# A change to a kernel

A Trainium2 kernel in raw Bass. Each change is traced through the code before it is run; then its result is given, and at the end why.

## The inputs

The reference program's inputs, by name, type and shape:

~~~text
L0_attn_a_x: float32 [2, 2048, 256]
L0_attn_a_gamma: float32 [256]
L0_attn_a_w_qkva: float32 [768, 256]
L0_attn_b_W_q: float32 [256, 1024]
L0_attn_b_W_k: float32 [256, 1024]
L0_attn_b_W_v: float32 [256, 1024]
L0_attn_b_W_o: float32 [1024, 256]
L0_ffn_W1: float32 [1024, 256]
L0_ffn_b1: float32 [1024]
L0_ffn_W2: float32 [256, 1024]
L0_ffn_b2: float32 [256]
~~~

## The kernel

This version passes the check below. Parts that the changes do not touch are left out, as marked.

~~~python
import concourse.bass as bass
from concourse import mybir
from contextlib import ExitStack
FP32 = mybir.dt.float32
FP32R = mybir.dt.float32r
ALU = mybir.AluOpType
ACT = mybir.ActivationFunctionType
START = 1
P = 128
B, T, D = 2, 2048, 256
DC = D // P
BLK = 512
CH = BLK // P
NBLK = T // BLK
TILES = T // P
FF = 1024
FC = FF // P
H, DK = 16, 64
PAIRS = H // 2
SUB = 2 * P
NSUB = T // SUB
GP = 4
UNITS = NSUB * 4
QKVA = 3 * D
LN_EPS = 1e-5
RMS_EPS = 1e-12
def hybrid_kernel(nc, x_d, gamma_d, wqkva_d, wq_d, wk_d, wv_d, wo_d, w1_d, b1_d, w2_d, b2_d, out_d):
# ... lines 28 to 31 left out
    with outer:
        def sbuf(stack, name, shape, dtype=FP32):
            return stack.enter_context(nc.sbuf_tensor(name, shape, dtype))
        def semaphores(stack):
            used = []
            @stack.callback
            def _():
                with nc.Block() as block:
                    @block.gpsimd
                    def _(pool):
                        nums = sorted(s.num for s in used)
                        starts = [n for n in nums if n - 1 not in nums]
                        ends = [n + 1 for n in nums if n + 1 not in nums]
                        for first, end in zip(starts, ends):
                            pool.sem_clear(range(first, end))
                for s in used:
                    nc.release_semaphore(s)
            def sem(name):
                used.append(nc.alloc_semaphore(name))
                return used[-1]
# ... lines 52 to 55 left out
        ident = sbuf(outer, "ident", [P, P])
        wv_hi = sbuf(outer, "wv_hi", [P, DC, H * DK], FP32R)
        wv_lo = sbuf(outer, "wv_lo", [P, DC, H * DK], FP32R)
# ... lines 59 to 73 left out
        bank = [outer.enter_context(nc.psum_tensor(f"bank{i}", [P, BLK], FP32)) for i in range(8)]
        w1t_dram = nc.dram_tensor("w1t_scratch", (P, DC * FF), FP32, kind="Internal").ap()
        w2t_dram = nc.dram_tensor("w2t_scratch", (P, FC * D), FP32, kind="Internal").ap()
        wqk_dram = [nc.dram_tensor(f"wqk_{part}_scratch", (P, PAIRS, 2, DC * P), FP32, kind="Internal").ap()
                    for part in ("hi", "lo")]
        def start_counts(eng, *semaphores_of_eng):
            for s in semaphores_of_eng:
                for one in (s if isinstance(s, list) else [s]):
                    eng.sem_inc(one, START)
        def rows(b, i, c=0, n=1):
            return xres[:, bass.ds((i * CH + (b * TILES + c)) * D, n * D)]
        class LayerNorm:
# ... lines 86 to 97 left out
            def dve_statistics(self, dve, b, i, n):
                for c in range(CH):
                    nc.vector.bn_stats(ln_stats[:, b, c, :], rows(b, i, c)).then_inc(self.stats_done[b], 1)
                dve.wait_ge(self.stats_done[b], START + (n + 1) * CH)
                nc.vector.memset(ln_filler[:, :], 0.0)
                for c in range(CH):
                    nc.vector.bn_aggr(ln_moments[:, b, c, :], ln_stats[:, b, c, :]).then_inc(self.moments_done[b], 1)
            def pool_rstd(self, pool, b, n):
                pool.wait_ge(self.moments_done[b], START + (n + 1) * CH)
# ... lines 107 to 154 left out
        with ExitStack() as st:
# ... lines 156 to 188 left out
            XB, KV, AB, QB, YB = (0, 1), (2, 3), 4, 5, (6, 7)
            WAB, SUMB = (2, 3, 4), 6
            WT = 2 * DC * FF // BLK
# ... lines 192 to 296 left out
                def project(b, i, h):
                    if h == 0:
                        pe.wait_ge(ln.low_done[b], START + (i + 1) * DC)
                    other = 1 - b
                    for what, dst, part, ready in (("kv", KV[h], 1, kv_ready), ("a", AB, 2, a_ready), ("q", QB, 0, q_ready)):
                        if what == "kv":
                            pe.wait_ge(scan_done[other], START + (i + b) * DC - (DC - 1 - h if b else 0))
                        elif h:
                            pe.wait_ge((gate_done if what == "a" else y_done)[b], START + i * DC + 1)
                        else:
                            pe.wait_ge((gate_done if what == "a" else y_done)[other], START + (i + b) * DC)
                        for k in range(DC):
                            cols = slice(part * D + h * P, part * D + (h + 1) * P)
                            last = pe_split_product(bank[dst][:, :], wa_hi[:, k, cols], wa_lo[:, k, cols],
                                                    ln.xhi[:, b, k, :], ln.xlo[:, b, k, :], k, DC - 1)
                        last.then_inc(ready[b], 1)
# ... lines 313 to 482 left out
        def feed_forward(tag, stage, w1t, w2t, final):
            with ExitStack() as st:
# ... lines 485 to 496 left out
                XB, HB, OB = (0, 1), (2, 3), ((4, 5), (6, 7))
                LAG = 2
# ... lines 499 to 557 left out
                def _(pool):
                    start_counts(pool, b2_added)
                    def iteration(i, first, last):
                        for b in range(B):
                            if not (last and final):
                                ln.pool_rstd(pool, b, n0 + i + 1)
                            pool.wait_ge(ln.normalised[b], START + (n0 + i + 1) * CH)
                            nc.gpsimd.tensor_tensor(rows(b, i, 0, CH).rearrange("p (n d) -> p n d", d=D),
                                                    rows(b, i, 0, CH).rearrange("p (n d) -> p n d", d=D),
                                                    b2_sb[:, None, :].to_broadcast([P, CH, D]),
                                                    ALU.add).then_inc(b2_added[b], 1)
                            if first and not final:
                                for m in range(4):
                                    pool.wait_ge(raw_high, b * 4 + m + 1)
                                    nc.gpsimd.tensor_tensor(split_view(ring_lo, m), raw_view(m),
                                                            split_view(ring_hi, m).bitcast(FP32),
                                                            ALU.subtract).then_inc(raw_low, 1)
                    steps(iteration, lambda: None)(pool)
# ... lines 576 to 629 left out
                    def high(b, i, f):
                        act.wait_ge(gelu_done, START + i * (2 * FC) + b * FC + f + 1)
                        nc.scalar.copy(hid_hi[:, b, f, :], hidden[:, f % 4, :]).then_inc(hhigh_done, 1)
# ... lines 633 to 700 left out
        with ExitStack() as st:
            sem, sems = semaphores(st)
            causal = sbuf(st, "causal", [P, P])
            qt = sbuf(st, "qt", [P, PAIRS, B, 2, P])
            kt = sbuf(st, "kt", [P, PAIRS, B, 2, P])
            v_all = sbuf(st, "v_all", [P, 2, B, H * DK])
            krow = sbuf(st, "krow", [P, 2, 2, 4, P])
            urow = sbuf(st, "urow", [P, 2, 4, P])
            sc_a = sbuf(st, "sc_a", [P, 4, 4, P])
            sc_b = ln.xn[:, :, :, :].rearrange("p b c d -> p (b c d)").rearrange("p (k m t) -> p k m t", k=4, m=4)
            ut = sbuf(st, "ut", [P, 2, 4, P])
            o_sum = sbuf(st, "o_sum", [P, 2, 2, BLK])
            ot_hi = sbuf(st, "ot_hi", [P, 2, 4, P], FP32R)
            ot_lo = sbuf(st, "ot_lo", [P, 2, 4, P], FP32R)
            state = sbuf(st, "state", [P, 2, 2, 4, P])
# ... lines 716 to 719 left out
            u_ready, ut_done, os_done = sem("C_u"), sem("C_ut"), sem("C_os")
            d_ready, d_added = sem("C_d"), sem("C_da")
            o_ready, o_added, o_high, o_low = sem("C_o"), sem("C_oa"), sem("C_oh"), sem("C_ol")
            urow_ready, urow_done = sem("C_urp"), sem("C_urow")
            krow_ready, krow_done = sem("C_krp"), sem("C_krow")
            out_ready, x_added = sem("C_out"), sem("C_xadd")
            SB, CB = (0, 1, 2, 3), (4, 5, 6, 7)
            QKB = (SB[0], CB[0], SB[1], CB[1], CB[2], SB[2], CB[3], SB[3])
            VB = (SB[0], CB[0], SB[1], CB[1])
            XB = ((SB[0], CB[0]), (SB[1], CB[1]))
            n0 = 2 * NBLK
            LAST_STATE = UNITS - 2
            block = st.enter_context(nc.Block())
            def unit_of(j):
                return j // 4, j // 2 % 2, j % 2
            def norm_after(j):
                return j // 8 + 1 if j % 8 == 5 else None
            def qk_set(j):
                if j % 4 == 0:
                    return j // 2 + 1 if j < UNITS else None
                return (j + 1) // 2 if j % 4 == 3 and j + 1 < UNITS else None
            def v_set(j):
                if j % 4 == 1:
                    return j // 4 * 2 + 1
                return j // 4 * 2 + 2 if j % 4 == 2 and j + 2 < UNITS else None
            def half(h):
                return slice(h * DK, (h + 1) * DK)
            @block.sync
            def _(sp):
                for s in range(1, 2 * NSUB):
                    for pp in range(GP):
                        sp.wait_ge(qk_ready, 8 * (s - 1) + 2 * pp + 2)
                        p, cols = s % 2 * GP + pp, slice(pp * BLK, (pp + 1) * BLK)
                        for part, ring in ((0, ring_hi), (1, ring_lo)):
                            sp.dma_start(ring[:, cols].bitcast(FP32),
                                         wqk_dram[part][:, p, :, :].rearrange("p x c -> p (x c)"))\
                                .then_inc(slot_loaded[pp], 16)
                sp.wait_ge(v_ready, 4 * 2 * NSUB)
                sp.dma_start(wv_hi[:, :, :].rearrange("p a b -> p (a b)").bitcast(FP32), w1t_dram).then_inc(tern_loaded, 16)
                sp.dma_start(wv_lo[:, :, :].rearrange("p a b -> p (a b)").bitcast(FP32), w2t_dram).then_inc(tern_loaded, 16)
                for pp in range(GP):
                    sp.wait_ge(slot_loaded[pp], 32 * (2 * NSUB - 1))
                sp.wait_ge(tern_loaded, 32)
            @block.gpsimd
            def _(pool):
                nc.gpsimd.memset(state[:, :, :, :, :], 0.0).then_inc(state_zero, 1)
                nc.gpsimd.memset(causal[:, :], 1.0).then_inc(mask_zero, 1)
                pool.wait_ge(mask_zero, 1)
                nc.gpsimd.affine_select(out=causal[:, :], in_=causal[:, :], compare_op=ALU.is_ge, fill=0.0,
                                        base=0, pattern=[[1, P]], channel_multiplier=-1).then_inc(masks_done, 1)
                for j in range(UNITS + 1):
                    if j:
                        for g in range(2):
                            pool.wait_ge(o_high, 2 * (j - 1) + g + 1)
                            nc.gpsimd.tensor_tensor(ot_lo[:, g, :, :].rearrange("p m t -> p (m t)"), o_sum[:, (j - 1) % 2, g, :],
                                                    ot_hi[:, g, :, :].rearrange("p m t -> p (m t)").bitcast(FP32),
                                                    ALU.subtract).then_inc(o_low, 1)
                    if norm_after(j + 1):
                        for b in range(B):
                            ln.pool_rstd(pool, b, n0 + norm_after(j + 1))
            @block.tensor
            def _(pe):
                def project(s, banks_free):
                    n, hf = s // 2, s % 2
                    pe.wait_ge(ln.low_done[1], START + (n0 + n // 2 + 1) * DC)
                    for pp in range(GP):
                        if s:
                            pe.wait_ge(slot_loaded[pp], 32 * s)
                        for x, part in ((0, 1), (1, 0)):
                            banks_free(2 * pp + x)
                            dst = bank[QKB[2 * pp + x]][:, :].rearrange("p (b t) -> p b t", b=B)
                            for k in range(DC):
                                at = ((pp * 2 + part) * DC + k) * P
                                tok = slice(n % 2 * SUB, (n % 2 + 1) * SUB)
                                last = pe_split_product(dst, ring_hi[:, at:at + P], ring_lo[:, at:at + P],
                                                        ln.xhi[:, :, k, tok], ln.xlo[:, :, k, tok], k, DC - 1)
                            last.then_inc(qk_ready, 1)
                def values(s, banks, banks_free):
                    n, c = s // 2, s % 2
                    for b in range(B):
                        pe.wait_ge(ln.low_done[b], START + (n0 + n // 2 + 1) * DC)
                    for m in range(4):
                        b, part = m // 2, m % 2
                        banks_free(m)
                        tok = slice((n % 2 * 2 + c) * P, (n % 2 * 2 + c + 1) * P)
                        cols = slice(part * BLK, (part + 1) * BLK)
                        dst = bank[banks[m]][:, :]
                        for k in range(DC):
                            x_hi, x_lo = ln.xhi[:, b, k, tok], ln.xlo[:, b, k, tok]
                            nc.tensor.matmul(dst, x_hi, wv_hi[:, k, cols], start=(k == 0), stop=False)
                            nc.tensor.matmul(dst, x_hi, wv_lo[:, k, cols], start=False, stop=False)
                            last = nc.tensor.matmul(dst, x_lo, wv_hi[:, k, cols], start=False, stop=(k == DC - 1))
                        last.then_inc(v_ready, 1)
                def scores_of(j, keys, banks_free, ready):
                    n, c, hf = unit_of(j)
                    for g in range(2):
                        for m in range(4):
                            p, b = hf * GP + g * 2 + m // 2, m % 2
                            for h in range(2):
                                if m == 0:
                                    banks_free(2 * g + h)
                                last = nc.tensor.matmul(bank[SB[2 * g + h]][:, m * P:(m + 1) * P], keys(g, m, h),
                                                        qt[half(h), p, b, c, :], start=True, stop=True)
                                if m == 3:
                                    last.then_inc(ready, 1)
                def by_state(j):
                    n, c, hf = unit_of(j)
# ... lines 827 to 832 left out
                def u_by_scores(j):
                    for g in range(2):
                        pe.wait_ge(a_masked, 4 * j + 2 * g + 2)
                        for m in range(4):
                            for h in range(2):
                                last = nc.tensor.matmul(bank[CB[2 * g + h]][half(h), m * P:(m + 1) * P], krow[:, j % 2, g, m, half(h)],
                                                        sc_a[:, 2 * g + h, m, :], start=False, stop=True, skip_group_check=True)
                                if m == 3:
                                    last.then_inc(u_ready, 1)
                def state_change(j):
                    n, c, hf = unit_of(j)
                    for g in range(2):
                        pe.wait_ge(b_masked, 4 * j + g + 1)
                        pe.wait_ge(urow_done, 2 * j + g + 1)
                        for m in range(4):
                            p, b = hf * GP + g * 2 + m // 2, m % 2
                            for h in range(2):
                                k, u = krow[:, j % 2, g, m, half(h)], urow[:, g, m, half(h)]
                                v = v_all[:, c, b, p * P + h * DK:p * P + (h + 1) * DK]
                                dst = bank[SB[g]]
                                nc.tensor.matmul(dst[half(h), m * P + h * DK:m * P + (h + 1) * DK], k, k,
                                                 start=(m == 0), stop=True, skip_group_check=True)
                            for h in range(2):
                                k, u = krow[:, j % 2, g, m, half(h)], urow[:, g, m, half(h)]
                                v = v_all[:, c, b, p * P + h * DK:p * P + (h + 1) * DK]
                                last = nc.tensor.matmul(dst[half(h), m * P + (1 - h) * DK:m * P + (2 - h) * DK], u, v,
                                                        start=False, stop=True, skip_group_check=True)
                        last.then_inc(d_ready, 1)
                def o_by_scores(j):
                    n, c, hf = unit_of(j)
                    pe.wait_ge(v_done, 4 * (2 * n + c + 1))
                    pe.wait_ge(b_masked, 4 * (j + 1))
                    for g in range(2):
# ... lines 866 to 869 left out
                                                        v_all[:, c, b, p * P + h * DK:p * P + (h + 1) * DK],
                                                        sc_b[:, 2 * g + h, m, :], start=(m == 0), stop=True, skip_group_check=True)
                        last.then_inc(o_ready, 1)
                def transposes(src, banks, ready):
                    for g in range(2):
                        for m in range(4):
                            last = nc.tensor.transpose(bank[banks[g]][:, m * P:(m + 1) * P], src(g, m), ident[:, :])
                        last.then_inc(ready, 1)
                def out_product(j, to):
                    n, c, hf = unit_of(j)
                    for b in range(B):
                        for g in range(2):
                            pe.wait_ge(o_low, 2 * j + g + 1)
                            for e in range(2):
                                p, m = hf * GP + g * 2 + e, 2 * e + b
                                dst = bank[to][:, b * D:(b + 1) * D]
                                w = [x[:, p * D:(p + 1) * D] for x in (wo_hi, wo_lo)]
                                first, done = g == 0 and e == 0, g == 1 and e == 1
                                nc.tensor.matmul(dst, ot_hi[:, g, m, :], w[0], start=first, stop=False)
                                nc.tensor.matmul(dst, ot_hi[:, g, m, :], w[1], start=False, stop=False)
                                last = nc.tensor.matmul(dst, ot_lo[:, g, m, :], w[0], start=False, stop=done)
                    last.then_inc(out_ready, 1)
                def k_rows(j, banks):
                    n, c, hf = unit_of(j)
                    transposes(lambda g, m: kt[:, hf * GP + g * 2 + m // 2, m % 2, c, :], banks, krow_ready)
                def between(j):
                    if j >= 1:
                        def s_free(x):
                            if x < 2 and j - 1 < LAST_STATE:
                                pe.wait_ge(d_added, 2 * (j - 1) + x + 1)
                            elif x >= 2:
                                pe.wait_ge(o_added, 2 * (j - 1) + x - 1)
                    else:
                        def s_free(x):
                            pass
                    def free(bank_of):
                        if bank_of in CB:
                            if j < UNITS:
                                pe.wait_ge(os_done, 4 * j + CB.index(bank_of) + 1)
                        else:
                            s_free(SB.index(bank_of))
                    if qk_set(j) is not None:
                        s = qk_set(j)
                        project(s, lambda x: free(QKB[x]))
                        if j < LAST_STATE:
                            pe.wait_ge(ut_done, 4 * (j + 1))
                            pe.wait_ge(qk_done, 8 * s + 2)
                            transposes(lambda g, m: ut[:, g, m, :], (SB[0], CB[0]), urow_ready)
                        pe.wait_ge(qk_done, 8 * s + 3)
                        if j:
                            out_product(j - 1, SB[1])
                        pe.wait_ge(qk_done, 8 * (s + 1))
                        k_rows(j + 1, (CB[2], CB[3]))
                    else:
                        if v_set(j) is not None:
                            values(v_set(j), VB, lambda x: free(VB[x]))
                        if norm_after(j):
                            pe.wait_ge(v_done, 4 * (v_set(j) + 1) - 2)
                            ln.pe_transpose(pe, 0, n0 + norm_after(j), XB[0])
                            pe.wait_ge(v_done, 4 * (v_set(j) + 1))
                            ln.pe_transpose(pe, 1, n0 + norm_after(j), XB[1])
                        for x in (*SB[2:], *CB):
                            free(x)
                        if j < LAST_STATE:
                            pe.wait_ge(ut_done, 4 * (j + 1))
                            transposes(lambda g, m: ut[:, g, m, :], (SB[2], SB[3]), urow_ready)
                        if j:
                            out_product(j - 1, CB[2])
                        if v_set(j) is not None:
                            pe.wait_ge(v_done, 4 * (v_set(j) + 1))
                        if norm_after(j):
                            for b in range(B):
                                pe.wait_ge(ln.low_done[b], START + (n0 + norm_after(j) + 1) * DC)
                        if j + 1 < UNITS:
                            k_rows(j + 1, (CB[1], CB[3]))
                pe.wait_ge(state_zero, 1)
                values(0, (SB[3], CB[3], SB[2], CB[2]), lambda x: None)
                project(0, lambda x: pe.wait_ge(v_done, {4: 4, 5: 3, 6: 2, 7: 1}.get(x, 0)) if x >= 4 else None)
                pe.wait_ge(qk_done, 8)
                k_rows(0, (CB[2], CB[3]))
                for j in range(UNITS + 1):
                    if j < UNITS:
                        n, c, hf = unit_of(j)
                        pe.wait_ge(qk_done, 8 * (2 * n + hf + 1))
                        if j:
                            if j - 1 < LAST_STATE:
                                pe.wait_ge(urow_done, 2 * j)
                            if j > 1:
                                pe.wait_ge(x_added, j - 1)
                        scores_of(j, lambda g, m, h: kt[half(h), hf * GP + g * 2 + m // 2, m % 2, c, :], lambda x: None, a_ready)
                        pe.wait_ge(krow_done, 2 * (j + 1))
                        if j > 1:
                            pe.wait_ge(d_added, 2 * (j - 1))
                        by_state(j)
                    if j:
                        pe.wait_ge(ut_done, 4 * j)
                        scores_of(j - 1, lambda g, m, h: ut[half(h), g, m, :],
                                  lambda x: pe.wait_ge(a_masked, 4 * j + x + 1) if j < UNITS else None, b_ready)
                    if j < UNITS:
                        u_by_scores(j)
                    if j:
                        if j - 1 < LAST_STATE:
                            state_change(j - 1)
# ... lines 973 to 975 left out
            def _(act):
                def store_qk(s, x):
                    act.wait_ge(qk_ready, 8 * s + x + 1)
                    to = (kt, qt)[x % 2]
                    nc.scalar.copy(to[:, s % 2 * GP + x // 2, :, :, :].rearrange("p b c t -> p (b c t)"),
                                   bank[QKB[x]][:, :]).then_inc(qk_done, 1)
                def store_v(s, banks, m):
                    act.wait_ge(v_ready, 4 * s + m + 1)
                    nc.scalar.copy(v_all[:, s % 2, m // 2, m % 2 * BLK:(m % 2 + 1) * BLK], bank[banks[m]][:, :])\
                        .then_inc(v_done, 1)
                def high(j, g):
                    act.wait_ge(o_added, 2 * j + g + 1)
                    nc.scalar.copy(ot_hi[:, g, :, :].rearrange("p m t -> p (m t)"), o_sum[:, j % 2, g, :]).then_inc(o_high, 1)
                def store_rows(to, banks, ready, done, count):
                    for g in range(2):
                        act.wait_ge(ready, count + g + 1)
                        nc.scalar.copy(to(g), bank[banks[g]][:, :]).then_inc(done, 1)
                def store_k_rows(j, banks):
                    store_rows(lambda g: krow[:, j % 2, g, :, :].rearrange("p m t -> p (m t)"), banks, krow_ready, krow_done, 2 * j)
                for m in range(4):
                    store_v(0, (SB[3], CB[3], SB[2], CB[2]), m)
                for x in range(8):
                    store_qk(0, x)
                store_k_rows(0, (CB[2], CB[3]))
                for j in range(UNITS + 1):
                    if j < UNITS:
                        for x in range(4):
                            g, h = x // 2, x % 2
                            act.wait_ge(u_ready, 4 * j + x + 1)
                            nc.scalar.copy(ut[half(h), g, :, :].rearrange("p m t -> p (m t)"), bank[CB[x]][half(h), :])\
                                .then_inc(ut_done, 1)
                        for x in range(4):
                            g, h = x // 2, x % 2
                            nc.scalar.copy(o_sum[half(1 - h), j % 2, g, :], bank[CB[x]][half(1 - h), :]).then_inc(os_done, 1)
                    if qk_set(j) is not None:
                        for x in range(8):
                            store_qk(qk_set(j), x)
                            if j and x < 2:
                                high(j - 1, x)
                        if j < LAST_STATE:
                            store_rows(lambda g: urow[:, g, :, :].rearrange("p m t -> p (m t)"), (SB[0], CB[0]),
                                       urow_ready, urow_done, 2 * j)
                        store_k_rows(j + 1, (CB[2], CB[3]))
                    else:
                        for m in range(4):
                            if v_set(j) is not None:
                                store_v(v_set(j), VB, m)
                            if m < 2:
                                high(j - 1, m)
                        if norm_after(j):
                            for b in range(B):
                                ln.act_high(act, b, n0 + norm_after(j), XB[b])
                        if j < LAST_STATE:
                            store_rows(lambda g: urow[:, g, :, :].rearrange("p m t -> p (m t)"), (SB[2], SB[3]),
                                       urow_ready, urow_done, 2 * j)
                        if j + 1 < UNITS:
                            store_k_rows(j + 1, (CB[1], CB[3]))
            @block.vector
            def _(dve):
                def mask_scores(j, to, ready, masked):
                    for x in range(4):
                        dve.wait_ge(ready, 4 * j + x + 1)
                        nc.vector.tensor_tensor(to[:, x, :, :], bank[SB[x]][:, :].rearrange("p (m t) -> p m t", m=4),
                                                causal[:, None, :].to_broadcast([P, 4, P]), ALU.mult).then_inc(masked, 1)
                dve.wait_ge(masks_done, 1)
                dve.wait_ge(state_zero, 1)
                for j in range(UNITS + 1):
                    if j < UNITS:
                        mask_scores(j, sc_a, a_ready, a_masked)
                    if j:
                        n, c, hf = unit_of(j - 1)
                        mask_scores(j - 1, sc_b, b_ready, b_masked)
                        for g in range(2 if j - 1 < LAST_STATE else 0):
                            dve.wait_ge(d_ready, 2 * (j - 1) + g + 1)
                            dst = state[:, hf, g, :, :].rearrange("p m t -> p (m t)")
                            nc.vector.tensor_tensor(dst, bank[SB[g]][:, :], dst, ALU.add).then_inc(d_added, 1)
                        for g in range(2):
                            dve.wait_ge(o_ready, 2 * (j - 1) + g + 1)
                            dve.wait_ge(os_done, 4 * (j - 1) + 2 * g + 2)
                            dst = o_sum[:, (j - 1) % 2, g, :]
                            nc.vector.tensor_tensor(dst, bank[SB[2 + g]][:, :], dst, ALU.add).then_inc(o_added, 1)
                    if norm_after(j):
                        for b in range(B):
                            dve.wait_ge(ln.rstd_done[b], START + n0 + norm_after(j) + 1)
                            ln.dve_normalise(dve, b, norm_after(j) % NBLK, n0 + norm_after(j), ln_rstd)
                        for b in range(B):
                            ln.dve_low(dve, b, n0 + norm_after(j), XB[b])
                    if norm_after(j + 1):
                        if norm_after(j + 1) == NBLK:
                            dve.wait_ge(x_added, 8)
                        for b in range(B):
                            ln.dve_statistics(dve, b, norm_after(j + 1) % NBLK, n0 + norm_after(j + 1))
                    if j:
# ... lines 1069 to 1072 left out
                        if j > 1:
                            dve.wait_ge(x_added, j - 1)
                        nc.vector.tensor_tensor(rows_of, bank[to][:, :].rearrange("p (b d) -> p b d", b=B), rows_of,
                                                ALU.add).then_inc(x_added, 1)
        feed_forward("D", 3, w1t_again, w2t_again, True)
_INS = ["L0_attn_a_x", "L0_attn_a_gamma", "L0_attn_a_w_qkva", "L0_attn_b_W_q", "L0_attn_b_W_k", "L0_attn_b_W_v",
        "L0_attn_b_W_o", "L0_ffn_W1", "L0_ffn_b1", "L0_ffn_W2", "L0_ffn_b2"]
_OUTS = [((B, T, D), "float32")]
def kernel(**inputs):
# ... lines 1082 to 1087 left out
    for name in _INS:
        a = _np.ascontiguousarray(inputs[name])
        arrays[f"in_{name}_dram"] = a
        args.append(nc.dram_tensor(f"in_{name}_dram", a.shape, _mybir.dt.from_np(a.dtype), kind="ExternalInput").ap())
    for i, (shape, dtype) in enumerate(_OUTS):
        dt = _mybir.dt.from_np(_np.dtype(dtype))
        args.append(nc.dram_tensor(f"out_{i}_dram", shape, dt, kind="ExternalOutput").ap())
# ... lines 1095 to 1099 left out
~~~

## The check

Each version is built for the chip and then run in the instruction-level simulator with its race detector on. The run must end, and the outputs must be finite and agree with the reference within bounds. A version can fail by a data race, a semaphore race, a deadlock, NaN or inf, wrong values, a read of memory that it has not written, or a refusal by the build. The simulator fills memory that was never written with NaN and refuses most reads of bytes that still belong to an earlier tile.

## Change 1, to the kernel above

~~~diff
--- before.py
+++ after.py
@@ -76,6 +76,7 @@
         w2t_dram = nc.dram_tensor("w2t_scratch", (P, FC * D), FP32, kind="Internal").ap()
         wqk_dram = [nc.dram_tensor(f"wqk_{part}_scratch", (P, PAIRS, 2, DC * P), FP32, kind="Internal").ap()
                     for part in ("hi", "lo")]
+        rows_dram = {x: nc.dram_tensor(f"{x}_rows_scratch", (P, 4, 8 * 32), FP32, kind="Internal").ap() for x in ("k", "u")}
         def start_counts(eng, *semaphores_of_eng):
             for s in semaphores_of_eng:
                 for one in (s if isinstance(s, list) else [s]):
@@ -706,9 +707,12 @@
             v_all = sbuf(st, "v_all", [P, 2, B, H * DK])
             krow = sbuf(st, "krow", [P, 2, 2, 4, P])
             urow = sbuf(st, "urow", [P, 2, 4, P])
+            k32 = sbuf(st, "k32", [P, 4, 2, 4, 32])
             sc_a = sbuf(st, "sc_a", [P, 4, 4, P])
             sc_b = ln.xn[:, :, :, :].rearrange("p b c d -> p (b c d)").rearrange("p (k m t) -> p k m t", k=4, m=4)
             ut = sbuf(st, "ut", [P, 2, 4, P])
+            turned = sc_a[:, 0:2, :, :].rearrange("p a m t -> p (a m t)").rearrange("p (t g m d) -> p t g m d", t=4, g=2, m=4)
+            landed = sc_a[:, 2:4, :, :].rearrange("p a m t -> p (a m t)").rearrange("p (r g m d) -> p r g m d", r=4, g=2, m=4)
             o_sum = sbuf(st, "o_sum", [P, 2, 2, BLK])
             ot_hi = sbuf(st, "ot_hi", [P, 2, 4, P], FP32R)
             ot_lo = sbuf(st, "ot_lo", [P, 2, 4, P], FP32R)
@@ -720,8 +724,8 @@
             u_ready, ut_done, os_done = sem("C_u"), sem("C_ut"), sem("C_os")
             d_ready, d_added = sem("C_d"), sem("C_da")
             o_ready, o_added, o_high, o_low = sem("C_o"), sem("C_oa"), sem("C_oh"), sem("C_ol")
-            urow_ready, urow_done = sem("C_urp"), sem("C_urow")
-            krow_ready, krow_done = sem("C_krp"), sem("C_krow")
+            u_turned, u_saved, u_landed, urow_done = sem("C_uturned"), sem("C_usaved"), sem("C_uland"), sem("C_urow")
+            k_turned, k_saved, k_landed, krow_done = sem("C_kturned"), sem("C_ksaved"), sem("C_kland"), sem("C_krow")
             out_ready, x_added = sem("C_out"), sem("C_xadd")
             SB, CB = (0, 1, 2, 3), (4, 5, 6, 7)
             QKB = (SB[0], CB[0], SB[1], CB[1], CB[2], SB[2], CB[3], SB[3])
@@ -744,22 +748,51 @@
                 return j // 4 * 2 + 2 if j % 4 == 2 and j + 2 < UNITS else None
             def half(h):
                 return slice(h * DK, (h + 1) * DK)
+            def ring_of(ring, x, pp, pairs=1):
+                return ring[:, :].rearrange("p (n x c) -> p n x c", n=GP, x=2)[:, pp:pp + pairs, x, :]
             @block.sync
             def _(sp):
-                for s in range(1, 2 * NSUB):
-                    for pp in range(GP):
-                        sp.wait_ge(qk_ready, 8 * (s - 1) + 2 * pp + 2)
-                        p, cols = s % 2 * GP + pp, slice(pp * BLK, (pp + 1) * BLK)
+                def move(scratch, turned_tile, landed_tile, saved, landing, count):
+                    sp.dma_start(scratch, turned_tile.rearrange("p t g m d -> p t (g m d)")).then_inc(saved, 16)
+                    sp.wait_ge(saved, 16 * (count + 1))
+                    for t in range(4):
+                        sp.dma_start(landed_tile[t * 32:(t + 1) * 32, :, :, :, :].rearrange("p r g m d -> p r (g m d)"),
+                                     scratch.rearrange("(r p) t c -> t p r c", r=4)[t]).then_inc(landing, 16)
+                def move_k(j):
+                    sp.wait_ge(k_turned, 2 * (j + 1))
+                    move(rows_dram["k"], k32[:, :, :, :, :], k32[:, :, :, :, :], k_saved, k_landed, j)
+                def move_u(j):
+                    sp.wait_ge(u_turned, 2 * (j + 1))
+                    move(rows_dram["u"], turned, landed, u_saved, u_landed, j)
+                def load_weights(s, x):
+                    for pp in range(0, GP, 2):
+                        sp.wait_ge(qk_ready, 8 * (s - 1) + GP * (1 - x) + pp + 2)
+                        pair = slice(s % 2 * GP + pp, s % 2 * GP + pp + 2)
                         for part, ring in ((0, ring_hi), (1, ring_lo)):
-                            sp.dma_start(ring[:, cols].bitcast(FP32),
-                                         wqk_dram[part][:, p, :, :].rearrange("p x c -> p (x c)"))\
-                                .then_inc(slot_loaded[pp], 16)
-                sp.wait_ge(v_ready, 4 * 2 * NSUB)
-                sp.dma_start(wv_hi[:, :, :].rearrange("p a b -> p (a b)").bitcast(FP32), w1t_dram).then_inc(tern_loaded, 16)
-                sp.dma_start(wv_lo[:, :, :].rearrange("p a b -> p (a b)").bitcast(FP32), w2t_dram).then_inc(tern_loaded, 16)
-                for pp in range(GP):
-                    sp.wait_ge(slot_loaded[pp], 32 * (2 * NSUB - 1))
+                            sp.dma_start(ring_of(ring, x, pp, 2).bitcast(FP32), wqk_dram[part][:, pair, x, :])\
+                                .then_inc(slot_loaded[(1 - x) * 2 + pp // 2], 16)
+                move_k(0)
+                for x in (1, 0):
+                    load_weights(1, x)
+                for j in range(UNITS):
+                    if j < LAST_STATE:
+                        move_u(j)
+                    s = qk_set(j)
+                    if s is not None and s + 1 < 2 * NSUB:
+                        load_weights(s + 1, 1)
+                    if j + 1 < UNITS:
+                        move_k(j + 1)
+                    if s is not None and s + 1 < 2 * NSUB:
+                        load_weights(s + 1, 0)
+                    if j == UNITS - 3:
+                        sp.wait_ge(v_ready, 4 * 2 * NSUB)
+                        sp.dma_start(wv_hi[:, :, :].rearrange("p a b -> p (a b)").bitcast(FP32), w1t_dram).then_inc(tern_loaded, 16)
+                        sp.dma_start(wv_lo[:, :, :].rearrange("p a b -> p (a b)").bitcast(FP32), w2t_dram).then_inc(tern_loaded, 16)
+                for x in range(GP):
+                    sp.wait_ge(slot_loaded[x], 32 * (2 * NSUB - 1))
                 sp.wait_ge(tern_loaded, 32)
+                sp.wait_ge(k_landed, 64 * UNITS)
+                sp.wait_ge(u_landed, 64 * LAST_STATE)
             @block.gpsimd
             def _(pool):
                 nc.gpsimd.memset(state[:, :, :, :, :], 0.0).then_inc(state_zero, 1)
@@ -779,21 +812,23 @@
                             ln.pool_rstd(pool, b, n0 + norm_after(j + 1))
             @block.tensor
             def _(pe):
-                def project(s, banks_free):
+                def project(s, banks_free, after_keys=None):
                     n, hf = s // 2, s % 2
                     pe.wait_ge(ln.low_done[1], START + (n0 + n // 2 + 1) * DC)
-                    for pp in range(GP):
-                        if s:
-                            pe.wait_ge(slot_loaded[pp], 32 * s)
-                        for x, part in ((0, 1), (1, 0)):
-                            banks_free(2 * pp + x)
-                            dst = bank[QKB[2 * pp + x]][:, :].rearrange("p (b t) -> p b t", b=B)
+                    for x, part in ((0, 1), (1, 0)):
+                        for pp in range(GP):
+                            if s and pp % 2 == 0:
+                                pe.wait_ge(slot_loaded[x * 2 + pp // 2], 32 * s)
+                            banks_free(GP * x + pp)
+                            dst = bank[QKB[GP * x + pp]][:, :].rearrange("p (b t) -> p b t", b=B)
                             for k in range(DC):
                                 at = ((pp * 2 + part) * DC + k) * P
                                 tok = slice(n % 2 * SUB, (n % 2 + 1) * SUB)
                                 last = pe_split_product(dst, ring_hi[:, at:at + P], ring_lo[:, at:at + P],
                                                         ln.xhi[:, :, k, tok], ln.xlo[:, :, k, tok], k, DC - 1)
                             last.then_inc(qk_ready, 1)
+                        if x == 0 and after_keys:
+                            after_keys()
                 def values(s, banks, banks_free):
                     n, c = s // 2, s % 2
                     for b in range(B):
@@ -835,25 +870,25 @@
                         pe.wait_ge(a_masked, 4 * j + 2 * g + 2)
                         for m in range(4):
                             for h in range(2):
-                                last = nc.tensor.matmul(bank[CB[2 * g + h]][half(h), m * P:(m + 1) * P], krow[:, j % 2, g, m, half(h)],
+                                last = nc.tensor.matmul(bank[CB[2 * g + h]][half(h), m * P:(m + 1) * P],
+                                                        krow[:, j % 2, g, m, half(h)],
                                                         sc_a[:, 2 * g + h, m, :], start=False, stop=True, skip_group_check=True)
                                 if m == 3:
                                     last.then_inc(u_ready, 1)
                 def state_change(j):
                     n, c, hf = unit_of(j)
+                    pe.wait_ge(urow_done, 2 * (j + 1))
                     for g in range(2):
                         pe.wait_ge(b_masked, 4 * j + g + 1)
-                        pe.wait_ge(urow_done, 2 * j + g + 1)
                         for m in range(4):
                             p, b = hf * GP + g * 2 + m // 2, m % 2
                             for h in range(2):
-                                k, u = krow[:, j % 2, g, m, half(h)], urow[:, g, m, half(h)]
-                                v = v_all[:, c, b, p * P + h * DK:p * P + (h + 1) * DK]
+                                k = krow[:, j % 2, g, m, half(h)]
                                 dst = bank[SB[g]]
                                 nc.tensor.matmul(dst[half(h), m * P + h * DK:m * P + (h + 1) * DK], k, k,
                                                  start=(m == 0), stop=True, skip_group_check=True)
                             for h in range(2):
-                                k, u = krow[:, j % 2, g, m, half(h)], urow[:, g, m, half(h)]
+                                u = urow[:, g, m, half(h)]
                                 v = v_all[:, c, b, p * P + h * DK:p * P + (h + 1) * DK]
                                 last = nc.tensor.matmul(dst[half(h), m * P + (1 - h) * DK:m * P + (2 - h) * DK], u, v,
                                                         start=False, stop=True, skip_group_check=True)
@@ -870,11 +905,6 @@
                                                         v_all[:, c, b, p * P + h * DK:p * P + (h + 1) * DK],
                                                         sc_b[:, 2 * g + h, m, :], start=(m == 0), stop=True, skip_group_check=True)
                         last.then_inc(o_ready, 1)
-                def transposes(src, banks, ready):
-                    for g in range(2):
-                        for m in range(4):
-                            last = nc.tensor.transpose(bank[banks[g]][:, m * P:(m + 1) * P], src(g, m), ident[:, :])
-                        last.then_inc(ready, 1)
                 def out_product(j, to):
                     n, c, hf = unit_of(j)
                     for b in range(B):
@@ -889,9 +919,6 @@
                                 nc.tensor.matmul(dst, ot_hi[:, g, m, :], w[1], start=False, stop=False)
                                 last = nc.tensor.matmul(dst, ot_lo[:, g, m, :], w[0], start=False, stop=done)
                     last.then_inc(out_ready, 1)
-                def k_rows(j, banks):
-                    n, c, hf = unit_of(j)
-                    transposes(lambda g, m: kt[:, hf * GP + g * 2 + m // 2, m % 2, c, :], banks, krow_ready)
                 def between(j):
                     if j >= 1:
                         def s_free(x):
@@ -910,16 +937,10 @@
                             s_free(SB.index(bank_of))
                     if qk_set(j) is not None:
                         s = qk_set(j)
-                        project(s, lambda x: free(QKB[x]))
-                        if j < LAST_STATE:
-                            pe.wait_ge(ut_done, 4 * (j + 1))
-                            pe.wait_ge(qk_done, 8 * s + 2)
-                            transposes(lambda g, m: ut[:, g, m, :], (SB[0], CB[0]), urow_ready)
-                        pe.wait_ge(qk_done, 8 * s + 3)
-                        if j:
+                        def out_of_former():
+                            pe.wait_ge(qk_done, 8 * s + 3)
                             out_product(j - 1, SB[1])
-                        pe.wait_ge(qk_done, 8 * (s + 1))
-                        k_rows(j + 1, (CB[2], CB[3]))
+                        project(s, lambda x: free(QKB[x]), out_of_former if j else None)
                     else:
                         if v_set(j) is not None:
                             values(v_set(j), VB, lambda x: free(VB[x]))
@@ -930,9 +951,6 @@
                             ln.pe_transpose(pe, 1, n0 + norm_after(j), XB[1])
                         for x in (*SB[2:], *CB):
                             free(x)
-                        if j < LAST_STATE:
-                            pe.wait_ge(ut_done, 4 * (j + 1))
-                            transposes(lambda g, m: ut[:, g, m, :], (SB[2], SB[3]), urow_ready)
                         if j:
                             out_product(j - 1, CB[2])
                         if v_set(j) is not None:
@@ -940,24 +958,18 @@
                         if norm_after(j):
                             for b in range(B):
                                 pe.wait_ge(ln.low_done[b], START + (n0 + norm_after(j) + 1) * DC)
-                        if j + 1 < UNITS:
-                            k_rows(j + 1, (CB[1], CB[3]))
                 pe.wait_ge(state_zero, 1)
-                values(0, (SB[3], CB[3], SB[2], CB[2]), lambda x: None)
-                project(0, lambda x: pe.wait_ge(v_done, {4: 4, 5: 3, 6: 2, 7: 1}.get(x, 0)) if x >= 4 else None)
-                pe.wait_ge(qk_done, 8)
-                k_rows(0, (CB[2], CB[3]))
+                project(0, lambda x: None)
+                values(0, VB, lambda m: pe.wait_ge(qk_done, m + 1))
                 for j in range(UNITS + 1):
                     if j < UNITS:
                         n, c, hf = unit_of(j)
-                        pe.wait_ge(qk_done, 8 * (2 * n + hf + 1))
-                        if j:
-                            if j - 1 < LAST_STATE:
-                                pe.wait_ge(urow_done, 2 * j)
-                            if j > 1:
-                                pe.wait_ge(x_added, j - 1)
-                        scores_of(j, lambda g, m, h: kt[half(h), hf * GP + g * 2 + m // 2, m % 2, c, :], lambda x: None, a_ready)
-                        pe.wait_ge(krow_done, 2 * (j + 1))
+                        if j > 1:
+                            pe.wait_ge(x_added, j - 1)
+                        def pairs_ready(x):
+                            if x % 2 == 0:
+                                pe.wait_ge(qk_done, 8 * (2 * n + hf) + 6 + x)
+                        scores_of(j, lambda g, m, h: kt[half(h), hf * GP + g * 2 + m // 2, m % 2, c, :], pairs_ready, a_ready)
                         if j > 1:
                             pe.wait_ge(d_added, 2 * (j - 1))
                         by_state(j)
@@ -966,6 +978,7 @@
                         scores_of(j - 1, lambda g, m, h: ut[half(h), g, m, :],
                                   lambda x: pe.wait_ge(a_masked, 4 * j + x + 1) if j < UNITS else None, b_ready)
                     if j < UNITS:
+                        pe.wait_ge(krow_done, 2 * (j + 1))
                         u_by_scores(j)
                     if j:
                         if j - 1 < LAST_STATE:
@@ -976,8 +989,8 @@
             def _(act):
                 def store_qk(s, x):
                     act.wait_ge(qk_ready, 8 * s + x + 1)
-                    to = (kt, qt)[x % 2]
-                    nc.scalar.copy(to[:, s % 2 * GP + x // 2, :, :, :].rearrange("p b c t -> p (b c t)"),
+                    to = (kt, qt)[x // GP]
+                    nc.scalar.copy(to[:, s % 2 * GP + x % GP, :, :, :].rearrange("p b c t -> p (b c t)"),
                                    bank[QKB[x]][:, :]).then_inc(qk_done, 1)
                 def store_v(s, banks, m):
                     act.wait_ge(v_ready, 4 * s + m + 1)
@@ -986,22 +999,31 @@
                 def high(j, g):
                     act.wait_ge(o_added, 2 * j + g + 1)
                     nc.scalar.copy(ot_hi[:, g, :, :].rearrange("p m t -> p (m t)"), o_sum[:, j % 2, g, :]).then_inc(o_high, 1)
-                def store_rows(to, banks, ready, done, count):
+                def store_rows(landed_tile, rows_tile, landing, count, done):
+                    act.wait_ge(landing, 64 * (count + 1))
                     for g in range(2):
-                        act.wait_ge(ready, count + g + 1)
-                        nc.scalar.copy(to(g), bank[banks[g]][:, :]).then_inc(done, 1)
-                def store_k_rows(j, banks):
-                    store_rows(lambda g: krow[:, j % 2, g, :, :].rearrange("p m t -> p (m t)"), banks, krow_ready, krow_done, 2 * j)
-                for m in range(4):
-                    store_v(0, (SB[3], CB[3], SB[2], CB[2]), m)
+                        nc.scalar.copy(rows_tile[:, g, :, :].rearrange("p m (r d) -> p m r d", r=4),
+                                       landed_tile[:, :, g, :, :].rearrange("p r m d -> p m r d")).then_inc(done, 1)
+                def store_u_rows(j):
+                    if j:
+                        act.wait_ge(d_ready, 2 * j)
+                    store_rows(landed, urow, u_landed, j, urow_done)
+                def store_k_rows(j):
+                    if j > 1:
+                        act.wait_ge(d_ready, 2 * (j - 1))
+                    store_rows(k32[:, :, :, :, :], krow[:, j % 2, :, :, :], k_landed, j, krow_done)
                 for x in range(8):
                     store_qk(0, x)
-                store_k_rows(0, (CB[2], CB[3]))
+                for m in range(4):
+                    store_v(0, VB, m)
+                store_k_rows(0)
                 for j in range(UNITS + 1):
                     if j < UNITS:
                         for x in range(4):
                             g, h = x // 2, x % 2
                             act.wait_ge(u_ready, 4 * j + x + 1)
+                            if x == 0 and 0 < j <= LAST_STATE:
+                                act.wait_ge(u_turned, 2 * j)
                             nc.scalar.copy(ut[half(h), g, :, :].rearrange("p m t -> p (m t)"), bank[CB[x]][half(h), :])\
                                 .then_inc(ut_done, 1)
                         for x in range(4):
@@ -1012,10 +1034,8 @@
                             store_qk(qk_set(j), x)
                             if j and x < 2:
                                 high(j - 1, x)
-                        if j < LAST_STATE:
-                            store_rows(lambda g: urow[:, g, :, :].rearrange("p m t -> p (m t)"), (SB[0], CB[0]),
-                                       urow_ready, urow_done, 2 * j)
-                        store_k_rows(j + 1, (CB[2], CB[3]))
+                            if x == 5 and j < LAST_STATE:
+                                store_u_rows(j)
                     else:
                         for m in range(4):
                             if v_set(j) is not None:
@@ -1026,19 +1046,36 @@
                             for b in range(B):
                                 ln.act_high(act, b, n0 + norm_after(j), XB[b])
                         if j < LAST_STATE:
-                            store_rows(lambda g: urow[:, g, :, :].rearrange("p m t -> p (m t)"), (SB[2], SB[3]),
-                                       urow_ready, urow_done, 2 * j)
-                        if j + 1 < UNITS:
-                            store_k_rows(j + 1, (CB[1], CB[3]))
+                            store_u_rows(j)
+                    if j + 1 < UNITS:
+                        store_k_rows(j + 1)
             @block.vector
             def _(dve):
                 def mask_scores(j, to, ready, masked):
                     for x in range(4):
                         dve.wait_ge(ready, 4 * j + x + 1)
+                        if x == 0 and to is sc_a and 0 < j <= LAST_STATE:
+                            dve.wait_ge(urow_done, 2 * j)
                         nc.vector.tensor_tensor(to[:, x, :, :], bank[SB[x]][:, :].rearrange("p (m t) -> p m t", m=4),
                                                 causal[:, None, :].to_broadcast([P, 4, P]), ALU.mult).then_inc(masked, 1)
+                def turn_keys(j):
+                    n, c, hf = unit_of(j)
+                    if j:
+                        dve.wait_ge(krow_done, 2 * j)
+                    for g in range(2):
+                        dve.wait_ge(qk_done, 8 * (2 * n + hf) + 2 * g + 2)
+                        first = hf * GP + g * 2
+                        nc.vector.transpose(k32[:, :, g, :, :],
+                                            kt[:, first:first + 2, :, c, :].rearrange("p n b (t i) -> p t (n b) i", i=32))\
+                            .then_inc(k_turned, 1)
+                def turn_u(j):
+                    dve.wait_ge(ut_done, 4 * (j + 1))
+                    for g in range(2):
+                        nc.vector.transpose(turned[:, :, g, :, :], ut[:, g, :, :].rearrange("p m (t i) -> p t m i", i=32))\
+                            .then_inc(u_turned, 1)
                 dve.wait_ge(masks_done, 1)
                 dve.wait_ge(state_zero, 1)
+                turn_keys(0)
                 for j in range(UNITS + 1):
                     if j < UNITS:
                         mask_scores(j, sc_a, a_ready, a_masked)
@@ -1049,11 +1086,16 @@
                             dve.wait_ge(d_ready, 2 * (j - 1) + g + 1)
                             dst = state[:, hf, g, :, :].rearrange("p m t -> p (m t)")
                             nc.vector.tensor_tensor(dst, bank[SB[g]][:, :], dst, ALU.add).then_inc(d_added, 1)
+                    if j < LAST_STATE:
+                        turn_u(j)
+                    if j:
                         for g in range(2):
                             dve.wait_ge(o_ready, 2 * (j - 1) + g + 1)
                             dve.wait_ge(os_done, 4 * (j - 1) + 2 * g + 2)
                             dst = o_sum[:, (j - 1) % 2, g, :]
                             nc.vector.tensor_tensor(dst, bank[SB[2 + g]][:, :], dst, ALU.add).then_inc(o_added, 1)
+                    if j + 1 < UNITS:
+                        turn_keys(j + 1)
                     if norm_after(j):
                         for b in range(B):
                             dve.wait_ge(ln.rstd_done[b], START + n0 + norm_after(j) + 1)
~~~

### Trace

1. The diff, in order.
 - `rows_dram`: two Internal DRAM scratches of shape (P, 4, 256), "k" and "u".
 - Tiles: new `k32` (4*2*4*32*4 = 4096 bytes per partition). `turned` aliases `sc_a[:, 0:2]` and `landed` aliases `sc_a[:, 2:4]`.
 - Semaphores: `urow_ready` and `krow_ready` give way to turned, saved and landed semaphores for u and k.
 - SP: `move`, `move_k`, `move_u`, `load_weights`. Weights now load by part x and pairs of pp, and `slot_loaded` is reindexed.
 - PE: `project` does four keys, then four queries, with an `after_keys` hook. `transposes` and `k_rows` are gone. The prologue runs `project(0)` before `values(0, VB, ...)`. `scores_of` gets `pairs_ready`, and the `krow_done` wait moves.
 - ACT: `store_qk` order, `store_rows` from landed tiles, new waits on `d_ready` and `u_turned`.
 - DVE: `turn_keys`, `turn_u`, and a `urow_done` wait before `sc_a` is overwritten.

2. Does the three-step transpose give the right rows? The Trainium skill's VectorE page says this transpose works on independent 32x32 blocks. So `k32[32r+i, t, g, m, d] = kt[32r+d, token 32t+i]`. The save puts this in scratch row 32r+i. The landing for t reads `"(r p) t c -> t p r c"[t]` into partitions 32t+p, giving `k32[32t+i, r, g, m, d]`. ACT then rearranges (r d) into 128 features. The result is token rows with feature 32r+d. In the `kt` view, n steps 512 and b steps 256, so `(n b)` merges. Each operand has three free dims. The mapping holds.

3. Can landings overwrite something still being read? In `move`, the save reads `k32` and `sp.wait_ge(saved, 16 * (count + 1))` precedes the landings. Only one save per stream is outstanding. For k, `turn_keys(j)` waits `krow_done >= 2*j`, and ACT reached that only after `k_landed >= 64*j`. So neither the scratch nor `k32` is reused early. Each landing batch is 4*16 = 64, and the next starts only after the former is consumed, so partial counts do not mix.

4. Does the `sc_a` alias collide? `turn_u(j)` waits `ut_done >= 4*(j+1)`. ACT gave those after `u_ready` 4j+1 to 4j+4, so every `u_by_scores(j)` read has ended. Landings come later still. `mask_scores(j+1, sc_a)` waits `urow_done >= 2*(j+1)`. With UNITS = 32 and LAST_STATE = 30, j=0 gives 2 at unit 1, j=15 gives 32 at unit 16, and j=29 gives 60 at unit 30. Unit 31 has no u rows before it. This closes.

5. Weight slots. SP with x=1 increments slots 0 and 1; PE loop x=0 uses part=1 and waits those same slots. SP x=0 feeds slots 2 and 3. Two DMAs per slot and set give 32*s. For s=1 the key loads wait `qk_ready` 2 and 4, the query loads 6 and 8. For s=15 the key waits are 8*14+2 and +4. The reads of the former set are covered. The declared width of the rings is left out, so the rearrange in `ring_of` cannot be checked fully; each product addresses columns below 2048 as ((pp*2+part)*2+k)*128.

6. `krow` and `urow` reuse. `store_k_rows(j)` waits `d_ready >= 2*(j-1)`, meaning `state_change(j-2)` is done: j=2 waits 2, j=31 waits 60 = 2*30, which exists. `store_u_rows(j)` waits 2j, up to 58. `state_change(j-1)` needs `urow_done` 2j, produced one step earlier, so there is no cycle. `ut` is overwritten after `u_turned >= 2*j`, and after PE's earlier reads through `u_ready`.

7. Could SP's order stall? After `move_k(0)`, which needs DVE's `turn_keys(0)` at `qk_done` 2 and 4, it loads set 1. In unit j it does `move_u(j)`, then key weights for s+1, `move_k(j+1)`, then query weights. PE's `project(s)` uses weights loaded in an earlier unit, so nothing depends on a later SP entry. At j=29, `v_set(29)` = 15 brings `v_ready` to 64 = 4*16, which is the awaited count. No cycle shows.

8. The prologue's banks. `VB = (SB[0], CB[0], SB[1], CB[1])` is banks 0, 4, 1, 5. `QKB` is banks 0, 4, 1, 5, 6, 2, 7, 3. `project(0)` fills all eight. `values(0, VB, lambda m: pe.wait_ge(qk_done, m + 1))` rewrites banks 0, 4, 1, 5 after key copies 1 to 4. The keys are safely out.

9. What frees the value banks before unit 0's scores? At j=0 the guard `if j > 1: pe.wait_ge(x_added, j - 1)` is skipped. `scores_of(0, ..., pairs_ready, a_ready)` calls `pairs_ready(0)`, which is `qk_done >= 6`, then writes bank 0 with `start=True`. `pairs_ready(1)` waits nothing, and bank 1 is written. Bank 0 holds value product m=0 and bank 1 holds m=2.

10. Who reads those values? ACT runs `for x in range(8): store_qk(0, x)` and only then `store_v(0, VB, m)`, which reads banks 0, 4, 1, 5 and increments `v_done`. `qk_done` reaches 6 at the sixth `store_qk`, with two more ACT copies before `store_v(0, 0)` reads bank 0. So PE's condition can be met before the V read starts. Does another wait intervene? After `values(0)`, PE's next waits are `qk_done` 6 and, for x=2, 8. Neither implies any `v_done`. The first printed PE wait for these counts is `pe.wait_ge(v_done, 4 * (2 * n + c + 1))` in `o_by_scores(0)`, reached at j=1. `by_state` is partly left out, but it follows `scores_of`, so no line there can protect banks 0 and 1.

11. Could the passing version have had the same gap? There, V went to banks 3, 7, 2, 6 first, and `project(0)` waited `v_done` before x = 4..7 reused them; `qk_done >= 8` then covered the scores. Those waits left with the reordering. For later units, `between(j)` still has `pe.wait_ge(v_done, 4 * (v_set(j) + 1))`, so only set 0 is exposed.

12. Is it a conflict on the chip as well? The Trainium skill's PSUM page says that a TensorE write and a ScalarE read of one bank and quadrant at once collide, and that hardware does not arbitrate. Here the write and read name the same bytes: score columns m*128 of bank 0 against the full-bank V copy. If the write comes first, V for set 0 is replaced by scores.

13. The rest of unit 1: query banks 2 and 3 are covered by `qk_done` 16 at x=2, bank 1 by `qk_done` 14. `out_of_former` uses bank 1 after `qk_done >= 8*s+3`. These close.

14. Ranking. The transposition, counts and SP order hold. The fault that stands is the unordered pair in the prologue: PE's `scores_of(0)` writes to banks 0 and 1 against ACT's `store_v(0, ...)` reads. No semaphore chain orders them, and it arises at the first unit, ahead of any comparison of outputs. Corrupt V values would follow from it, but the race detector should stop the run first. The forecast is a data race on PSUM.

Verdict before the run: it fails with a data race (chance of passing: 4 in 100).

### Result

The version failed with a data race.

~~~text
PsumBankConflict: PSUM bank conflict (core 0): Activation READ(bank0) and the earlier PE WRITE(bank0) both use PSUM bank 0, partitions 0-31, and nothing orders them: the earlier instruction is PE instruction #1382 and engine Activation is only synchronized with PE instructions through #1363.
Prior Instruction I-4023 :  PE Matmult wait:S[C_qkd]>=6 out=[dt.float32@bank0_set:[[512, 128], [1, 128]]] in=[dt.float32@qt_set:[[4096, 64], [1, 128]], dt.float32@kt_set:[[4096, 64], [1, 128]]] start_tensor_calc=True stop_tensor_calc=True tile_size=(64, 128) tile_position=(0, 0) 
Current Instruction I-10569 : ACT TensorCopy wait:S[C_v]>=1 out=[dt.float32@v_all_set:[[4096, 128], [1, 512]]] in=[dt.float32@bank0_set:[[512, 128], [1, 512]]]  update:S[C_vd]++1
~~~

## Trying a fix

Step 10 found it: PE #1382, the score matmul behind C_qkd>=6, writes bank 0; the ACT copy behind C_v>=1 reads it, ordered only through #1363. Four `v_done` counts before unit 0 also cover bank 1, by_state's likely writes to banks 4 and 5, and state_change(0)'s `v_all` reads.

~~~diff
--- before.py
+++ after.py
@@ -962,4 +962,5 @@
                 project(0, lambda x: None)
                 values(0, VB, lambda m: pe.wait_ge(qk_done, m + 1))
+                pe.wait_ge(v_done, 4)
                 for j in range(UNITS + 1):
                     if j < UNITS:
~~~

All four `store_v(0, VB, m)` copies now precede the first score matmul. ACT reaches them after the eight `store_qk(0, x)` copies and needs only products PE has already issued, so no cycle forms; later units keep their own `v_done` waits. The remaining risk is a fault hidden so far in the row moves through DRAM or in left-out lines, since the first run stopped before unit 0's masking. The printed counts close, so passing is likelier. Chance of passing: 80 in 100.

The patched version passed the check.

The pass confirms that the `v_done` wait cures the fault in the simulator, though the patched version was not run on a chip. It gives up unit 0's early start at `qk_done` 6; the banks 4 and 5 clause rests on left-out lines of `by_state`. "stopped before unit 0's masking" is not shown: DVE's masking waits on `a_ready`, not on the V copies.

## Why change 1 failed

The rule that decides is the one in the Trainium skill's PSUM page: accesses by two engines to one bank and quadrant must be ordered. Before the change, `project(0)` waited `v_done` before it reused banks 6, 2, 7 and 3. Hardware does not arbitrate, so a run on a chip could go wrong, depending on timing: collision error 1004 with wrong reads, or scores copied as values.

The trace in hindsight. The forecast was right. Steps 9 and 10 decided it, naming the missing `v_done` before `scores_of(0)` and the pair later reported; step 11 names the protection that the passing kernel had. Step 10 touched `by_state`, partly left out, but rightly set it aside, since it follows the scores. Step 5 left the ring width open; the patched version builds and passes, which settles that doubt, and the transposition and SP order of steps 2 and 7, for the simulator only. The trace named no second fault, and the run of the patched version showed none.

To carry over. When a reordering puts a product in other PSUM banks, check for each bank that the next write to it is ordered after the copy that reads the product: by that copy's own count, by a count that the copying engine gives after it on a compute instruction or a drain, or by a chain of waits. A count that the engine gives before that copy does not order them.
